# A change to a kernel

A Trainium2 kernel in raw Bass. Each change is traced through the code before it is run; then its result is given, and at the end why.

## The inputs

The reference program's inputs, by name, type and shape:

~~~text
x: float32 [2, 512, 128]
ctx_1024: float32 [2, 77, 128]
mask_BxS2_ik0: int32 [2, 77]
L0_xattn_Wq: float32 [128, 128]
L0_xattn_Wk: float32 [128, 128]
L0_xattn_Wv: float32 [128, 128]
L0_xattn_Wo: float32 [128, 128]
L0_ffn_ln1_w: float32 [128]
L0_ffn_ln1_b: float32 [128]
L0_ffn_q_w: float32 [128, 128]
L0_ffn_q_b: float32 [128]
L0_ffn_k_w: float32 [128, 128]
L0_ffn_k_b: float32 [128]
L0_ffn_v_w: float32 [128, 128]
L0_ffn_v_b: float32 [128]
L0_ffn_o_w: float32 [128, 128]
L0_ffn_o_b: float32 [128]
L0_ffn_ln2_w: float32 [128]
L0_ffn_ln2_b: float32 [128]
L0_ffn_router_w: float32 [128, 16]
L0_ffn_fc1_w: float32 [16, 128, 512]
L0_ffn_fc1_b: float32 [16, 512]
L0_ffn_fc2_w: float32 [16, 512, 128]
L0_ffn_fc2_b: float32 [16, 128]
L1_xattn_Wq: float32 [128, 512]
L1_xattn_Wk: float32 [128, 512]
L1_xattn_Wv: float32 [128, 512]
L1_xattn_Wo: float32 [512, 128]
L1_xattn_bo: float32 [128]
L1_ffn_Wqkv: float32 [384, 128]
L1_ffn_bqkv: float32 [384]
L1_ffn_Wo: float32 [128, 128]
L1_ffn_bo: float32 [128]
L1_ffn_g1: float32 [128]
L1_ffn_be1: float32 [128]
L1_ffn_g2: float32 [128]
L1_ffn_be2: float32 [128]
L1_ffn_Wg: float32 [8, 128]
L1_ffn_W1: float32 [8, 128, 512]
L1_ffn_b1: float32 [8, 512]
L1_ffn_W2: float32 [8, 512, 128]
L1_ffn_b2: float32 [8, 128]
L2_xattn_Wq: float32 [1024, 128]
L2_xattn_Wk: float32 [1024, 128]
L2_xattn_Wv: float32 [1024, 128]
L2_xattn_Wu: float32 [128, 1024]
L2_xattn_bu: float32 [128]
L2_xattn_qn_w: float32 [64]
L2_xattn_qn_b: float32 [64]
L2_xattn_kn_w: float32 [64]
L2_xattn_kn_b: float32 [64]
L2_ffn_norm1_w: float32 [128]
L2_ffn_norm2_w: float32 [128]
L2_ffn_wq: float32 [128, 128]
L2_ffn_wk: float32 [128, 128]
L2_ffn_wv: float32 [128, 128]
L2_ffn_wo: float32 [128, 128]
L2_ffn_router_w: float32 [128, 8]
L2_ffn_sh_gate: float32 [128, 256]
L2_ffn_sh_up: float32 [128, 256]
L2_ffn_sh_down: float32 [256, 128]
L2_ffn_e_gate: float32 [8, 128, 256]
L2_ffn_e_up: float32 [8, 128, 256]
L2_ffn_e_down: float32 [8, 256, 128]
L3_xattn_Wq: float32 [1024, 128]
L3_xattn_Wk: float32 [1024, 128]
L3_xattn_Wv: float32 [1024, 128]
L3_xattn_Wo: float32 [128, 1024]
L3_xattn_bo: float32 [128]
L3_ffn_gate_v: float32 [8, 128]
L3_ffn_gate_g: float32 [8]
L3_ffn_gate_b: float32 [8]
L3_ffn_w1_v: float32 [8, 512, 128]
L3_ffn_w1_g: float32 [8, 512]
L3_ffn_b1: float32 [8, 512]
L3_ffn_w2_v: float32 [8, 128, 512]
L3_ffn_w2_g: float32 [8, 128]
L3_ffn_b2: float32 [8, 128]
~~~

## The kernel

This version passes the check below. Parts that the changes do not touch are left out, as marked.

~~~python
from contextlib import ExitStack
import numpy as np
import concourse.bass as bass
from concourse import mybir
ALU = mybir.AluOpType
ACT = mybir.ActivationFunctionType
F32 = mybir.dt.float32
BF16 = mybir.dt.bfloat16
I32 = mybir.dt.int32
AX_X = mybir.AxisListType.X
P = 128
B = 2
S = 512
TB = S // P
NT = B * TB
KV = 77
BANK = 512
# ... lines 18 to 22 left out
HALF, CHUNKS = 8 * KV, 5
# ... lines 24 to 30 left out
MOE = [
    dict(E=16, C=4, act=ACT.Gelu, W=1028),
    dict(E=8, C=4, act=ACT.Relu, W=1028),
    dict(E=8, C=2, act=ACT.Silu, W=768),
    dict(E=8, C=4, act=ACT.Silu, W=1028),
]
# ... lines 37 to 42 stand in the diff
    p = np.arange(P)
    f = np.float32
    return {
        "ident": np.eye(P, dtype=f),
        "headmask": (p[:, None] // DS == np.arange(HS)).astype(f),
        "halfmask": (p[:, None] // 64 == np.arange(2)).astype(f),
        "later": np.triu(np.ones((P, P), f), 1) * f(-1e30),
        "before": np.triu(np.ones((P, P), f)),
        "firstness": np.broadcast_to(16.0 - np.arange(16, dtype=f), (P, 16)),
        "neghalf": np.full((P, 16), -0.5, f),
        "ones": np.ones((P, P), f),
# ... lines 54 to 59 stand in the diff
    row = lambda v: np.broadcast_to(v.reshape(1, -1), (P, v.size))
    blocks = dict(constants())
    blocks["ctxT"] = inp["ctx_1024"].transpose(2, 0, 1).reshape(P, B * KV)
    for l in range(4):
# ... lines 64 to 80 left out
        if l == 0:
# ... lines 82 to 87 left out
            blocks["m0_b2"] = inp[m + "fc2_b"]
        if l == 1:
            blocks["h_wqkv"] = inp[m + "Wqkv"].T
            blocks["h_wo"] = inp[m + "Wo"].T
# ... lines 92 to 97 stand in the diff
                blocks["s2_" + k[1] + "_w"] = inp[m + k]
            blocks["s2_norm1"], blocks["s2_norm2"] = col(inp[m + "norm1_w"]), col(inp[m + "norm2_w"])
            blocks["m2_router"] = inp[m + "router_w"]
        if l == 3:
# ... lines 102 to 108 left out
def expert_layout(inp):
    up = lambda w: w
    down = lambda w: w.reshape(w.shape[0], -1, P, P).transpose(0, 2, 1, 3).reshape(w.shape[0], P, -1)
    bias = lambda v: v.reshape(v.shape[0], 4, P).transpose(0, 2, 1)
# ... lines 113 to 120 left out
    out.append(np.concatenate([inp[m + "w1_v"].transpose(0, 2, 1), down(inp[m + "w2_v"].transpose(0, 2, 1)), bias(inp[m + "b1"])], 2))
    return out
def cuts(at):
    return [at[n][0] + at[n][2] for n in ("x0_wo", "m0_b2", "m1_b2", "m2_router", "m3_b2")]
# ... lines 125 to 131 stand in the diff
            return ctx.enter_context(nc.sbuf_tensor(name, shape, dt))
        def sem(name):
            return ctx.enter_context(nc.semaphore(name))
        def sems(names):
            return [sem(n) for n in names.split()]
        ends = cuts(at)
        held = sb("held", [P, ends[-1]])
        def w(name, lo=0, hi=None):
            a, r, c = at[name]
            return held[0:r, a + lo:a + (c if hi is None else hi)]
        x_res = sb("x_res", [P, NT * P])
        r_res = sb("r_res", [P, NT * P])
# ... lines 144 to 150 left out
        var = sb("var", [P, 4, 16])
        rstd = sb("rstd", [P, 4, 16])
        small = sb("small", [P, 4, 64])
        arena = sb("arena", [P, ARENA])
# ... lines 155 to 160 stand in the diff
        act_pad = sb("act_pad", [P, 4])
        psum = ctx.enter_context(nc.psum_tensor("psum", [P, 8 * BANK], F32))
        def bank(n, lo, hi, rows=P):
            return psum[0:rows, n * BANK + lo:n * BANK + hi]
# ... lines 165 to 173 left out
        X = take(dict(qT=8192, E=4 * CHUNKED, PT=3 * CHUNKED, sq=2048, xn=NT * P))
# ... lines 175 to 187 left out
        U = take(dict(P=16 * S, q=8 * S, k=8 * S, v0=TB * HS * 32, top=32, mp=48, rest=16, xn=S, lg=NT * 16, gap=32,
# ... lines 189 to 204 left out
        M = take(dict(h=2 * 2048, s=2048, w2n=1024, s2=8 * P, diag=8 * P, gv=P, gwT=8, ga=P, gb=P, gc=P,
                      m12=256, pre=256, tot=16, mk=256, gT=NT * P, gates=NT * 16))
        logits, xn_moe = U["lg"], values_out_all[:, 1280:1280 + NT * P]
        gates = M["gates"].rearrange("p (t e) -> p t e", t=NT)
# ... lines 209 to 212 left out
        D = take(dict(past_M=12032, w=2 * 1028, xin=4 * P, xe=2 * P, h=2 * 512, y=4 * P, back=16 * P, loc=256, slot=64))
        ranks, row_sums = D["xin"][:, 0:P], D["xin"][:, 2 * P:2 * P + 64]
        chosen = [D["back"][:, n * 1024:(n + 1) * 1024] for n in range(2)]
        W0 = [wexp[:, 0, :], wexp[:, 1, :], D["w"][:, 0:1028], D["w"][:, 1028:2056]]
# ... lines 217 to 224 left out
        a_ps, a_ok, w_ps, w_ok, vw_ps, vw_ok, pads_ok, bias_ok, ext_ok = sems(
            "a_ps a_ok w_ps w_ok vw_ps vw_ok pads_ok bias_ok ext_ok")
        sc_ps, e_sub, e_exp, e_inv, e_mul, pT_ps, pT_ok, y_ps, x_done = sems(
            "sc_ps e_sub e_exp e_inv e_mul pT_ps pT_ok y_ps x_done")
        a_stat, a_rstd, h0_ok, b_xn, s_xTp, s_xT, qkv_ps = sems(
            "a_stat a_rstd h0_ok b_xn s_xTp s_xT qkv_ps")
        ones_set, wide_set, pj_ps, hi_ok, v_in_ok = sems("ones_set wide_set pj_ps hi_ok v_in_ok")
        k_split, q_split, n_in = sems("k_split q_split n_in")
        part_out = [sem(f"part_out{n}") for n in range(B)]
        rep_in = [sem(f"rep_in{n}") for n in range(4)]
        top_in = [sem(f"top_in{n}") for n in range(2)]
        us_ps, us_ok, ut_ps, ut_ok, uo_ps, ov_ok, top_ok = sems("us_ps us_ok ut_ps ut_ok uo_ps ov_ok top_ok")
        t_ccT, t_ccS, t_y = sems("t_ccT t_ccS t_y")
        m_stat, m_rstd, m_xn, m_xTp, m_xT, lg_ps, lg_ok = sems("m_stat m_rstd m_xn m_xTp m_xT lg_ps lg_ok")
        g_sub, g_exp, g_m, g_loc, gate_ok, gT_ps, gT_ok, b2_ps, b2_ok = sems(
            "g_sub g_exp g_m g_loc gate_ok gT_ps gT_ok b2_ps b2_ok")
        w_in = [sem(f"w_in{n}") for n in range(2)]
        h_ps, h_ok, sg_ok, h2_ok, ye_ps, acc_ok, w2n_ok = sems("h_ps h_ok sg_ok h2_ok ye_ps acc_ok w2n_ok")
        n_sq, n_max, n_inv, n_pow, n_ok, n_gv, n_gvT, n_diag, n_row, n_s2 = sems(
            "n_sq n_max n_inv n_pow n_ok n_gv n_gvT n_diag n_row n_s2")
        w0_in = [sem(f"w0_in{n}") for n in range(4)]
        d_stored = [sem(f"d_stored{n}") for n in range(4)]
        d_back = [sem(f"d_back{n}") for n in range(4)]
# ... lines 248 to 253 stand in the diff
            return bass.ds(i * P + j * S, P)
        class Steps:
            def __init__(self, eng, semaphore):
                self.eng, self.sem, self.base, self.n, self.i, self.per = eng, semaphore, 0, 0, None, 0
# ... lines 258 to 261 left out
                self.base, self.n, self.i = self.base + trips * self.per, 0, None
            def then(self, instruction):
                self.n += 1
# ... lines 265 to 276 stand in the diff
        FIRST_HALF = [0, 16, 24, 40]
        FIRST_A, FIRST_W = [0, 4, 6, 6], [0, 4, 6, 10]
        KEYS_PS = [0, 1, 1, 2]
# ... lines 280 to 398 left out
        def load_count(l, e, side):
            before = 16 * (WB[l][side] + 1) - 8 * side
# ... lines 401 to 447 left out
        def _(sp):
# ... lines 449 to 481 left out
            def load_group(u, x):
# ... lines 483 to 485 left out
                for n in range(3):
                    rows = slice(24 * n, 24 * n + 24)
# ... lines 488 to 497 left out
            def selfattn(u):
                store_split(u, 0)
                sp.wait_ge(ones_set, u + 1)
# ... lines 501 to 515 left out
                                load(2, side, side)
            selfattn(0)
            sp.wait_ge(uo_ps, 4 * 2 * GROUPS)
            for side in range(2, 4):
# ... lines 520 to 532 stand in the diff
                    selfattn(1)
                else:
                    for side in range(2):
                        load(l, side, side)
                with sp.Fori(0, (n - 2) // 2) as i:
                    for side in range(2):
                        sp.wait_ge(ye_ps, i * 4 + (2 + KB[l] + 2 * side + 2))
                        load(l, i * 2 + (side + 2), side)
                if n % 2:
                    sp.wait_ge(ye_ps, 2 + KB[l] + 2 * (n - 2))
                    load(l, n - 1, 0)
            block_done(sp, 8)
            sp.dma_start(out.rearrange("(t p) d -> p t d", p=P),
                         x_res[:, :].rearrange("p (t d) -> p t d", d=P)).then_inc(stored, 16)
            sp.wait_ge(stored, 16)
        @block.gpsimd
        def _(pool):
# ... lines 550 to 644 left out
            def queues():
                pool.wait_ge(slots_ok, 1)
                for side in range(4):
                    pool.wait_ge(d_stored[side], 16 * (1 + E0 // 4))
                for g, n in returns():
                    pool.indirect_dma_start(
# ... lines 651 to 656 stand in the diff
                gv = small[0:8, 0, 33:34]
                step.then(pool.tensor_tensor(gv, gv, half[0:8, 0:1], ALU.pow))
                pool.tensor_tensor(gv, gv, w("m3_gate_g"), ALU.mult).then_inc(n_pow, 1)
            def row_norms3():
# ... lines 661 to 664 left out
            def experts3():
                pool.wait_ge(n_s2, 2)
                with pool.Fori(0, 4) as i:
                    for side in range(2):
                        pool.wait_ge(w_in[side], i * 16 + 16 * (WB[3][side] + 1))
# ... lines 670 to 675 left out
            for l in range(4):
# ... lines 677 to 680 left out
                    selfattn(l // 2)
                if l in (1, 3):
                    all_tokens(m_stat, MOE_AT[l] + 1, m_rstd)
                if l == 0:
# ... lines 685 to 690 stand in the diff
                elif l == 3:
                    router_norm3()
                    row_norms3()
                    experts3()
        @block.scalar
        def _(act):
            act.sem_inc(h_ok, 4)
            act.sem_inc(d_h, 2)
# ... lines 699 to 740 left out
            def xattn(l):
# ... lines 742 to 756 left out
                if l == 2:
                    def square(n):
# ... lines 759 to 880 left out
            def gating(l):
                E_ = MOE[l]["E"]
# ... lines 883 to 895 left out
            def turned_gates(l):
                E_ = MOE[l]["E"]
                act.wait_ge(gT_ps, [1, 2, 0, 3][l])
                act.activation(gatesT[0:E_, :], psum[0:E_, GB[l] * BANK:(GB[l] + 2) * BANK], ACT.Copy).then_inc(gT_ok, 1)
            def experts(l):
                m = MOE[l]
                n, func = m["E"], m["act"]
                def hidden(e, side, b):
                    if l == 2:
                        for c in range(2):
                            act.wait_ge(h_ps, e * 8 + (HPB[l] + 4 * b + c + 1))
                            act.wait_ge(h2_ok, e * 4 + (2 * b + c + 1))
                            act.activation(sg[:, b, c * BANK:(c + 1) * BANK], bank(c, 0, BANK), func).then_inc(sg_ok, 1)
                        return
                    for c in range(4):
                        act.wait_ge(h_ps, e * 8 + (HPB[l] + 4 * b + c + 1))
                        if c == 0:
                            act.wait_ge(ye_ps, e * 2 + (2 + KB[l] + b - 1))
                        kw = dict(bias=wexp[:, side, 1024 + c:1025 + c])
                        if l == 3:
                            if c == 0:
                                act.wait_ge(w2n_ok, e + 1)
                            kw["scale"] = s1_now[:, side, c:c + 1]
                        act.activation(hT[:, b, c * BANK:(c + 1) * BANK], bank(c, 0, BANK), func, **kw).then_inc(h_ok, 1)
                act.preload_act_table(func)
                hidden(0, 0, 0)
                hidden(0, 0, 1)
                if l == 2:
                    gating(l)
                    act.preload_act_table(func)
                hidden(1, 1, 0)
                if l != 2:
                    gating(l)
                hidden(1, 1, 1)
                with act.Fori(0, n // 2 - 1) as i:
                    for side in range(2):
                        for b in range(B):
                            hidden(i * 2 + (side + 2), side, b)
                if l == 2:
# ... lines 935 to 940 stand in the diff
                act.activation(M["gv"][0:8, :], w("m3_gate_v"), ACT.Square, accum_out=small[0:8, 0, 32:33]).then_inc(n_gv, 1)
                act.wait_ge(n_gvT, 1)
                act.activation(M["gwT"], bank(7, 0, 8), ACT.Copy).then_inc(n_gv, 1)
            def norm_rows3():
                for n in range(2):
                    act.wait_ge(n_row, n + 1)
                    act.activation(M["s2"][:, n * BANK:(n + 1) * BANK], bank(4 + n, 0, BANK), ACT.Copy).then_inc(n_s2, 1)
            def experts0():
                def activate(e, side, i):
                    act.wait_ge(d_H, e + 1)
                    act.wait_ge(w0_in[side], i * 16 + 16)
                    for c in range(4):
                        last = act.activation(D["h"][:, side % 2 * BANK + c * P:side % 2 * BANK + (c + 1) * P],
                                              bank(2 + side % 2, c * P, (c + 1) * P), ACT.Gelu,
                                              bias=W0[side][:, 1024 + c:1025 + c])
                    last.then_inc(d_h, 1)
# ... lines 957 to 965 left out
            for l in range(4):
# ... lines 967 to 969 left out
                elif l == 3:
                    norms3()
                    moe_input(l)
# ... lines 973 to 983 stand in the diff
            dve.sem_inc(h2_ok, 4)
            dve.sem_inc(acc_ok, 2)
            dve.sem_inc(d_xe, 2)
            dve.sem_inc(x_done, 2)
            dve.sem_inc(d_y, 2)
            for side in range(4):
                dve.sem_inc(d_stored[side], 16)
            def mask_term():
                dve.wait_ge(in_mask, 16)
                step.then(dve.tensor_copy(mask_f, mask_i[:, :, :].rearrange("p b n -> p (b n)")))
                mask = mask_f.rearrange("p (b n) -> p b n", b=B).unsqueeze(2).broadcast_to([P, B, 2, 4 * KV])
                dve.tensor_scalar(ext, mask, 1.0, MASKED, ALU.subtract, ALU.mult).then_inc(ext_ok, 1)
# ... lines 996 to 1027 left out
            def wide(v, n=TB):
                return v.unsqueeze(1).broadcast_to([P, n, P])
# ... lines 1030 to 1033 left out
            def centre_weights():
                held_in(dve, 3)
                for v in (by_head(w("x2_wq")), by_head(w("x2_wk"))):
                    step.then(dve.tensor_reduce(small[:, 1, 0:16], v, AX_X, ALU.add))
                    step.then(dve.tensor_scalar(small[:, 1, 16:32], small[:, 1, 0:16], 1.0 / 64, None, ALU.mult))
                    step.then(dve.tensor_tensor(v, v, small[:, 1, 16:32].unsqueeze(2).broadcast_to([P, 16, 64]),
                                                ALU.subtract))
                dve.memset(small[:, 1, 63:64], 0.0).then_inc(centred, 1)
# ... lines 1042 to 1212 left out
            def selfattn(u):
# ... lines 1214 to 1231 left out
                def projected(b):
                    r_, x_ = (v[:, b * S:(b + 1) * S] for v in (r_res, x_res))
# ... lines 1234 to 1243 left out
                def routed(b):
                    E_ = MOE[l]["E"]
# ... lines 1246 to 1273 left out
            def experts_input(l, src):
# ... lines 1275 to 1283 left out
                E_ = MOE[l]["E"]
# ... lines 1285 to 1297 left out
            def two_token():
# ... lines 1299 to 1332 left out
                for b in range(B):
                    r_ = r_res[:, b * S:(b + 1) * S]
# ... lines 1335 to 1339 left out
            def norms3():
# ... lines 1341 to 1343 left out
                dve.tensor_scalar(M["gv"][0:8, :], w("m3_gate_v"), small[0:8, 0, 33:34], None, ALU.mult).then_inc(n_pow, 1)
# ... lines 1345 to 1350 left out
            def top_mask(dst, src, n, shape):
                bc = lambda v: v.unsqueeze(2).broadcast_to(shape)
                best = small[:, 0, 0:NT] if n == 0 else small[:, 0, 8:16]
                first = small[:, 0, 16:24]
                step.then(dve.tensor_reduce(best, src, AX_X, ALU.max))
                step.then(dve.tensor_tensor(dst, src, bc(best), ALU.is_equal))
                step.then(dve.tensor_tensor(dst, dst, w("firstness", 0, shape[2]).unsqueeze(1).broadcast_to(shape), ALU.mult))
                step.then(dve.tensor_reduce(first, dst, AX_X, ALU.max))
                step.then(dve.tensor_tensor(dst, dst, bc(first), ALU.is_equal))
            def gating(l):
                E_ = MOE[l]["E"]
                shape = [P, NT, E_]
                n = NT * E_
                bc = lambda v: v.unsqueeze(2).broadcast_to(shape)
                t3 = lambda v: v[:, 0:n].rearrange("p (t e) -> p t e", e=E_)
# ... lines 1366 to 1377 stand in the diff
                    dve.tensor_tensor(G_, ga, gb, ALU.add).then_inc(gate_ok, 1)
                else:
                    m1, m2 = (M["m12"][:, k * n:k * n + n] for k in range(2))
                    top_mask(t3(m1), LG, 0, shape)
                    step.then(dve.scalar_tensor_tensor(M["gc"][:, 0:n], m1, FMIN, logits[:, 0:n], ALU.mult, ALU.add))
                    top_mask(t3(m2), gc, 1, shape)
                    dve.tensor_tensor(gc, LG, bc(small[:, 0, 0:NT]), ALU.subtract).then_inc(g_sub, 1)
# ... lines 1385 to 1388 left out
                if l == 0:
                    m12 = M["m12"].rearrange("p (k t e) -> p k t e", k=2, t=NT)
                    pre = M["pre"].rearrange("p (k t e) -> p k t e", k=2, t=NT)
# ... lines 1392 to 1394 left out
                    dve.tensor_tensor(M["tot"], pre[:, 0, NT - 1, :], m12[:, 0, NT - 1, :], ALU.add).then_inc(g_m, 1)
                    dve.wait_ge(g_loc, 1)
                    step.then(dve.scalar_tensor_tensor(M["mk"], bank(0, 0, 2 * n), float(CAPACITY), M["m12"], ALU.is_le, ALU.mult))
# ... lines 1398 to 1400 left out
                if l == 2:
                    step.then(dve.tensor_reduce(small[:, 0, 0:NT], gc, AX_X, ALU.max))
                    dve.tensor_tensor(gc, gc, bc(small[:, 0, 0:NT]), ALU.subtract).then_inc(g_sub, 1)
                    dve.wait_ge(g_exp, 3)
                    step.then(dve.tensor_tensor(M["ga"][:, 0:n], m1, m2, ALU.add))
                    step.then(dve.tensor_tensor(ga, ga, gc, ALU.mult))
                    step.then(dve.tensor_reduce(total, ga, AX_X, ALU.add))
                    step.then(dve.reciprocal(total, total))
                    step.then(dve.tensor_tensor(G_, ga, bc(total), ALU.mult))
# ... lines 1410 to 1415 stand in the diff
                dve.wait_ge(gate_ok, [1, 2, 0, 3][l])
                dve.tensor_tensor(acc[:, :], acc[:, :], psum[:, BB[l] * BANK:(BB[l] + 2) * BANK], ALU.add).then_inc(b2_ok, 1)
                dve.wait_ge(b2_ok, [1, 2, 0, 3][l])
            def gates0():
                E_ = E0
                n = NT * E_
                shape = [P, NT, E_]
                bc = lambda v: v.unsqueeze(2).broadcast_to(shape)
                ga = M["ga"][:, 0:n].rearrange("p (t e) -> p t e", e=E_)
                G_ = gates[:, :, 0:E_]
# ... lines 1426 to 1428 left out
                step.then(dve.tensor_tensor(q3(M["pre"]), q3(M["mk"]),
                                            w("queue").unsqueeze(1).broadcast_to([P, 2 * NT, E_]), ALU.mult))
                step.then(dve.tensor_tensor(M["pre"], M["pre"], D["loc"], ALU.add))
                step.then(dve.tensor_reduce(place, q3(M["pre"]), AX_X, ALU.add))
                dve.tensor_copy(slot_i[:, 0:16], place).then_inc(slots_ok, 1)
                step.then(dve.tensor_tensor(M["ga"], M["mk"][:, 0:n], M["mk"][:, n:2 * n], ALU.add))
                step.then(dve.tensor_tensor(M["ga"], M["ga"], M["gc"], ALU.mult))
# ... lines 1436 to 1439 left out
                dve.tensor_tensor(G_, ga, bc(total), ALU.mult).then_inc(gate_ok, 1)
                dve.wait_ge(gate_ok, 1)
                mk4 = M["mk"].rearrange("p (k t e) -> p k t e", k=2, t=NT)
                for k in range(2):
# ... lines 1444 to 1450 stand in the diff
                        return
                    for c in range(2):
                        dve.wait_ge(sg_ok, e * 4 + (2 + 2 * b + c + 1))
                        dve.wait_ge(h_ps, e * 8 + (HPB[l] + 4 * b + 2 + c + 1))
                        if c == 0:
                            dve.wait_ge(ye_ps, e * 2 + (2 + KB[l] + b - 1))
                        dve.tensor_tensor(hT[:, b, c * BANK:(c + 1) * BANK], sg[:, b, c * BANK:(c + 1) * BANK],
                                          bank(2 + c, 0, BANK), ALU.mult).then_inc(h2_ok, 1)
                def gather(e, side, b):
                    dve.wait_ge(ye_ps, e * 2 + (2 + KB[l] + b + 1))
                    dve.wait_ge(acc_ok, e * 2 + (2 + KB[l] + b - 1))
                    for t in range(TB):
                        a = acc[:, b * S + t * P:b * S + t * P + P]
                        last = dve.scalar_tensor_tensor(a, bank(4 + b, t * P, t * P + P),
                                                        gflat[:, bass.ds(e + (b * TB + t) * 16, 1)], a, ALU.mult, ALU.add)
                    last.then_inc(acc_ok, 1)
# ... lines 1467 to 1474 stand in the diff
                def features(e, side, i):
                    dve.wait_ge(d_T, e + 1)
                    dve.tensor_scalar(D["xe"][:, side % 2 * P:(side % 2 + 1) * P], bank(side % 2, 0, P),
                                      w("s0_ln2_w"), w("s0_ln2_b"), ALU.mult, ALU.add).then_inc(d_xe, 1)
                def answer(e, side, i):
                    dve.wait_ge(d_O, e + 1)
                    dve.wait_ge(d_stored[side], i * 16 + 16)
                    dve.tensor_copy(D["y"][:, side * P:(side + 1) * P], bank(4 + side % 2, 0, P)).then_inc(d_y, 1)
                def selected(e, side, i):
                    if not isinstance(e, int) or e > 1:
                        dve.wait_ge(d_T, e - 1)
# ... lines 1486 to 1507 left out
                        last = dve.scalar_tensor_tensor(a, D["back"][:, n * P:(n + 1) * P], D["slot"][:, 48 + n:49 + n], a,
                                                        ALU.mult, ALU.add)
# ... lines 1510 to 1514 left out
            def last_norm():
# ... lines 1516 to 1521 left out
                dve.tensor_tensor(x_res[:, :], x_res[:, :], r_res[:, :], ALU.add).then_inc(f_done, 1)
                dve.wait_ge(f_done, 1)
            for l in range(4):
                xattn(l)
                if l == 1:
                    two_token()
                elif l == 3:
                    moe_input(l)
# ... lines 1530 to 1540 stand in the diff
        def _(pe):
            pe.sem_inc(ye_ps, 2)
            ident = w("ident")
            mm, turn = pe.matmul, pe.transpose
            def prep(l):
                L = XATTN[l]
                G, NH, dh = L["G"], L["H"], L["dh"]
                wk, wv, wo, cT = (w(n) for n in (f"x{l}_wk", f"x{l}_wv", f"x{l}_wo", "ctxT"))
                keys, values, out_rows = prepared(l)
                held_in(pe, [0, 2, 3, 4][l])
# ... lines 1551 to 1556 stand in the diff
                    pe.wait_ge(centred, 1)
                    for b in range(B):
                        for n in range(2):
                            last = mm(bank(2 * b + n, 0, BANK, KV), cT[:, b * KV:(b + 1) * KV],
# ... lines 1561 to 1573 left out
                def slot(entry):
                    n = entry - (2 if l == 2 else 3)
                    if n >= 0:
                        kind, i = kinds[n], n % len(parts)
# ... lines 1578 to 1613 left out
            def xattn(l):
# ... lines 1615 to 1660 left out
                Q = qT_all.rearrange("p (b g t) -> p b g t", b=B, g=8)
                rows = halves_of(keys_of_tokens[:, 0:len(prep_parts(l)) * HALF], l)
                VW = halves_of(values_out_all[:, 0:len(prep_parts(l)) * CHUNKED], l, CHUNKED)
                def scores(n, at):
# ... lines 1665 to 1669 left out
                    for lo, hi, g in pieces(l == 2):
                        tokens = Q[:, b, 4 * half + g, i * P:(i + 1) * P] if l == 2 else xT_all[:, t * P:(t + 1) * P]
                        last = mm(psum[:, first + lo:first + hi], tokens, rows[:, b, half, lo:hi], start=True, stop=True)
                    if l == 0:
                        flat = ext[:, b].rearrange("p r n -> p (r n)")
                        for lo, hi, _ in pieces(False):
                            last = mm(psum[:, first + lo:first + hi], ident_bf[:, :], flat[:, lo:hi], start=False, stop=True,
                                      skip_group_check=True)
# ... lines 1678 to 1734 left out
            def selfattn(u):
# ... lines 1736 to 1759 left out
                def turned_scores(c, k):
# ... lines 1761 to 1767 left out
                    if u == 0:
                        last = mm(bank(first, lo, lo + P), later_bf[:, :], ident_bf[:, :], start=False, stop=True,
                                  skip_group_check=True)
# ... lines 1771 to 1792 left out
                def values(n):
# ... lines 1794 to 1801 left out
                    for j in range(4):
                        last = mm(psum[32 * j:32 * j + 32, 7 * BANK + lo:8 * BANK], v_wide[b][:, kt, 4 * g + j, :],
                                  p_self[:, n // 2 % 2, kt % 2, j, lo:S], start=(kt == 0), stop=(kt == TB - 1),
                                  skip_group_check=True)
# ... lines 1806 to 1818 left out
                    turn_tiles(t_bank("tokens", b), xn_moe, b, ut_ps)
                def router(b):
                    E_ = MOE[l]["E"]
# ... lines 1822 to 1875 left out
            def experts_input(l, src):
# ... lines 1877 to 1879 left out
                E_ = MOE[l]["E"]
# ... lines 1881 to 1903 left out
            def norms3():
                held_in(pe, 4)
                pe.wait_ge(n_pow, 2)
                turn(bank(7, 0, 8), M["gv"][0:8, :], ident[0:8, 0:8]).then_inc(n_gvT, 1)
# ... lines 1908 to 1913 left out
            def gating(l):
                E_ = MOE[l]["E"]
                if l == 0:
                    pe.wait_ge(g_m, 1)
                    mm(bank(0, 0, 256), w("before"), M["m12"], start=True, stop=True)
                    mm(bank(0, 0, 256), w("ones"), M["pre"], start=False, stop=True, skip_group_check=True)
                    mm(bank(0, P, 256), w("ones"), M["tot"].unsqueeze(1).broadcast_to([P, NT, E_]),
                       start=False, stop=True, skip_group_check=True).then_inc(g_loc, 1)
# ... lines 1922 to 1927 stand in the diff
                pe.wait_ge(gate_ok, n)
                for t in range(NT):
                    last = turn(psum[0:E_, GB[l] * BANK + t * P:GB[l] * BANK + (t + 1) * P], gates[:, t, 0:E_], ident)
                last.then_inc(gT_ps, 1)
            def biases(l):
                E_ = MOE[l]["E"]
                n = [1, 2, 0, 3][l]
                pe.wait_ge(gT_ok, n)
                for t in range(NT):
                    last = mm(psum[:, BB[l] * BANK + t * P:BB[l] * BANK + (t + 1) * P], gatesT[0:E_, t * P:(t + 1) * P],
                              w(f"m{l}_b2"), start=True, stop=True)
                last.then_inc(b2_ps, 1)
                if l == 0:
                    pe.wait_ge(b2_ok, n)
            def experts(l):
                m = MOE[l]
                C = m["C"]
                def hidden(e, side, b):
                    if b == 0:
                        pe.wait_ge(w_in[side], load_count(l, e, side))
                    for c in range(4):
                        if l != 2:
                            pe.wait_ge(h_ok, e * 8 + (HB[l] + 4 * b + c + 1))
                        elif c < 2:
                            pe.wait_ge(sg_ok, e * 4 + (2 * b + c + 1))
                        else:
                            pe.wait_ge(h2_ok, e * 4 + (2 * b + c - 2 + 3))
                        mm(bank(c, 0, BANK), wexp[:, side, c * P:(c + 1) * P], xT_all[:, b * S:(b + 1) * S],
                           start=True, stop=True).then_inc(h_ps, 1)
                def output(e, side, b):
                    if l == 2:
                        pe.wait_ge(h2_ok, e * 4 + (4 + 2 * b + 2))
                    else:
                        pe.wait_ge(h_ok, e * 8 + (4 + HB[l] + 4 * b + 4))
                    pe.wait_ge(acc_ok, e * 2 + (KB[l] + b + 1))
                    if l == 3:
                        pe.wait_ge(w2n_ok, e + 1)
                    for t in range(TB):
                        for c in range(C):
                            down = w2n[:, side, c * P:(c + 1) * P] if l == 3 else wexp[:, side, BANK + c * P:BANK + (c + 1) * P]
                            last = mm(bank(4 + b, t * P, (t + 1) * P), hT[:, b, c * BANK + t * P:c * BANK + (t + 1) * P], down,
                                      start=(c == 0), stop=(c == C - 1))
                    last.then_inc(ye_ps, 1)
                if l == 2:
                    pe.wait_ge(ut_ok, t_count(1, "tokens", B - 1))
                    pe.wait_ge(us_ok, s_count(1, "router", B - 1))
                else:
                    pe.wait_ge(m_xT, l + 1)
                    pe.wait_ge(lg_ok, l // 2 + 1)
                expert_order(pe, l, hidden, output, lambda late: gating(l) if late else None)
            def experts0():
# ... lines 1979 to 1985 left out
                def hidden(e, side, i):
                    pe.wait_ge(w0_in[side], i * 16 + 16)
                    pe.wait_ge(d_xe, e + 3)
                    pe.wait_ge(d_h, e + 1)
                    for c in range(4):
                        last = mm(bank(2 + side % 2, c * P, (c + 1) * P), W0[side][:, c * P:(c + 1) * P],
                                  D["xe"][:, side % 2 * P:(side % 2 + 1) * P], start=True, stop=True)
                    last.then_inc(d_H, 1)
                def output(e, side, i):
                    pe.wait_ge(d_h, e + 3)
                    pe.wait_ge(d_y, e + 1)
                    for c in range(4):
                        last = mm(bank(4 + side % 2, 0, P), D["h"][:, side % 2 * BANK + c * P:side % 2 * BANK + (c + 1) * P],
                                  W0[side][:, BANK + c * P:BANK + (c + 1) * P], start=(c == 0), stop=(c == 3))
                    last.then_inc(d_O, 1)
# ... lines 2001 to 2006 left out
            for l in range(4):
# ... lines 2008 to 2010 left out
                elif l == 3:
                    norms3()
                    moe_input(l)
# ... lines 2014 to 2024 stand in the diff
    inp = {k: np.asarray(v) for k, v in inputs.items()}
    blocks = layout(inp)
    at, first = {}, 0
    for name, block in blocks.items():
        at[name] = (first, block.shape[0], block.shape[1])
        first += block.shape[1]
    packed = np.zeros((P, first), np.float32)
    for name, block in blocks.items():
        a, rows, cols = at[name]
        packed[0:rows, a:a + cols] = block
    mask = np.ascontiguousarray(np.broadcast_to(np.tile(inp["mask_BxS2_ik0"], (1, 4)), (P, B, 4 * KV)))
    arrays = {"x": np.ascontiguousarray(inp["x"].reshape(B * S, P)), "mask": mask, "packed": packed}
# ... lines 2037 to 2049 stand in the diff
~~~

## The check

Each version is built for the chip and then run in the instruction-level simulator with its race detector on. The run must end, and the outputs must be finite and agree with the reference within bounds. A version can fail by a data race, a semaphore race, a deadlock, NaN or inf, wrong values, a read of memory that it has not written, or a refusal by the build. The simulator fills memory that was never written with NaN and refuses most reads of bytes that still belong to an earlier tile.

## Change 1, to the kernel above

~~~diff
--- before.py
+++ after.py
@@ -37,6 +37,7 @@
 CAPACITY = 2 * -(-B * S // 16)
 E0 = 16
 SLOTS = E0 * CAPACITY
+TILES1 = B * S // P + 8 - 1
 assert CAPACITY == P
 HS, DS = 16, 8
 def constants():
@@ -54,6 +55,15 @@
         "nought": np.zeros((P, CHUNKED - HALF), f),
         "places": np.broadcast_to(np.arange(1, P + 1, dtype=f), (P, P)),
         "queue": np.broadcast_to(np.arange(E0, dtype=f) * CAPACITY - 1, (P, E0)),
+    }
+def queue_constants():
+    e = np.arange(8)
+    wide = lambda v: np.broadcast_to(np.asarray(v, np.float32).reshape(1, -1), (P, np.size(v)))
+    return {
+        "r_steps": wide(P * e),
+        "r_ahead": wide(P * (e[None, :] < e[:, None])),
+        "r_within": wide(e[None, :] <= e[:, None]),
+        "r_tile": wide(np.arange(16)),
     }
 def layout(inp):
     col = lambda v: v.reshape(-1, 1)
@@ -92,6 +102,7 @@
             for k in ("bqkv", "bo", "g1", "be1", "g2", "be2"):
                 blocks["h_" + k] = row(inp[m + k])
             blocks["m1_router"] = inp[m + "Wg"].T
+            blocks.update(queue_constants())
             blocks["m1_b2"] = inp[m + "b2"]
         if l == 2:
             for k in ("wq", "wk", "wv", "wo"):
@@ -125,7 +136,7 @@
 def row_layout(inp):
     w1, w2 = inp["L3_ffn_w1_v"], inp["L3_ffn_w2_v"]
     return np.concatenate([w1.reshape(8, 4, P, P).transpose(0, 2, 1, 3).reshape(8, P, 4 * P), w2], 2)
-def program(nc, x, mask, packed, experts, rows, out, answers, parts_q, parts_k, at):
+def program(nc, x, mask, packed, experts, rows, zeros, out, answers, queued, parts_q, parts_k, at):
     ctx = ExitStack()
     with ctx:
         def sb(name, shape, dt=F32):
@@ -155,6 +166,7 @@
         pool_pad = sb("pool_pad", [P, 8])
         n_sum = sb("n_sum", [P, 40])
         slot_i = sb("slot_i", [P, 16], I32)
+        tile_e = sb("tile_e", [P, 16], I32)
         s1_now = sb("s1_now", [P, 2, 4])
         ident_bf = sb("ident_bf", [P, P], BF16)
         later_bf = sb("later_bf", [P, P], BF16)
@@ -248,6 +260,8 @@
         slots_ok, d_hot = sems("slots_ok d_hot")
         d_T, d_xe, d_H, d_h, d_O, d_y, d_done = sems("d_T d_xe d_H d_h d_O d_y d_done")
         f_stat, f_rstd, f_done = sems("f_stat f_rstd f_done")
+        cleared, tiles_ok, sent = sems("cleared tiles_ok sent")
+        q_in = [sem(f"q_in{n}") for n in range(4)]
         t1_e, t1_p, t1_av = sems("t1_e t1_p t1_av")
         block = ctx.enter_context(nc.Block())
         def tile(i, j):
@@ -265,12 +279,13 @@
                 instruction.then_inc(self.sem, 1)
                 at = self.base + self.n
                 self.eng.wait_ge(self.sem, at if self.i is None else self.i * self.per + at)
+        AFTER0, HELD0, STORED0, BACK0 = E0, 2 + E0, 16 * (1 + E0 // 4), 16 * 4
         GROUPS, TICKS, LEAD = 4 * B, 8 * 4 * B, 12
         ROWS = 72
-        KB = [2 * n for n in np.cumsum([0, 0, 8, 9, 8]).tolist()]
-        HB = [0, 0, 64, 64, 128]
+        KB = [2 * n for n in np.cumsum([0, 0, 0, 9, 8]).tolist()]
+        HB = [0, 0, 0, 0, 64]
         HPB = [4 * n for n in KB]
-        WB = [[0, 0], [0, 0], [4, 4], [9, 8]]
+        WB = [[0, 0], [0, 0], [0, 0], [5, 4]]
         GB, BB = [6, 6, 6, 6], [6, 6, 6, 6]
         XT = [2, 4, 2, 2]
         HALVES = [16, 8, 16, 16]
@@ -520,13 +535,36 @@
                 load0(side, side)
             for e in range(8):
                 sp.dma_start(rows3[:, e, :], rows[e]).then_inc(n_in, 16)
+            sp.dma_start(queued, zeros).then_inc(cleared, 16)
             with sp.Fori(0, E0 // 4 - 1) as i:
                 for k in range(4):
                     load_ahead(i * 4 + k, k)
                     store_answer(i * 4 + k, k)
             for k in range(4):
                 store_answer(E0 - 4 + k, k)
-            for l in range(1, 4):
+            def queues1():
+                def weights(j):
+                    e = sp.value_load(tile_e[0:1, j:j + 1], min_val=0, max_val=7)
+                    src = experts[1].rearrange("e p n -> p e n")[:, bass.ds(e, 1), :]
+                    sp.dma_start(W0[j % 4].unsqueeze(1), src).then_inc(w0_in[j % 4], 16)
+                def tokens(j):
+                    sp.dma_start(D["xin"][:, j % 4 * P:(j % 4 + 1) * P], queued[j * P:(j + 1) * P, :]).then_inc(q_in[j % 4], 16)
+                sp.wait_ge(tiles_ok, 1)
+                for j in range(4):
+                    weights(j)
+                sp.wait_ge(sent, 16 * NT)
+                for j in range(4):
+                    tokens(j)
+                for j in range(TILES1):
+                    if j + 4 < TILES1:
+                        sp.wait_ge(d_T, AFTER0 + j + 1)
+                        tokens(j + 4)
+                        sp.wait_ge(d_O, AFTER0 + j + 1)
+                        weights(j + 4)
+                    sp.wait_ge(d_y, HELD0 + j + 1)
+                    sp.dma_start(answers[j * P:(j + 1) * P, :], D["y"][:, j % 4 * P:(j % 4 + 1) * P]).then_inc(d_stored[j % 4], 16)
+            queues1()
+            for l in range(2, 4):
                 n = MOE[l]["E"] + (l == 2)
                 sp.wait_ge(ye_ps, 2 + KB[l])
                 if l == 2:
@@ -651,6 +689,18 @@
                         D["back"][:, n * P:(n + 1) * P], None, answers,
                         bass.IndirectOffsetOnAxis(ap=slot_i[:, n:n + 1], axis=0))\
                         .then_inc(d_back[g], 16)
+            def queues1():
+                pool.wait_ge(cleared, 16)
+                pool.wait_ge(m_xn, 2 + B)
+                pool.wait_ge(slots_ok, 2)
+                for t in range(NT):
+                    pool.indirect_dma_start(queued, bass.IndirectOffsetOnAxis(ap=slot_i[:, t:t + 1], axis=0),
+                                            r_res[:, t * P:(t + 1) * P], None).then_inc(sent, 16)
+                for side in range(4):
+                    pool.wait_ge(d_stored[side], STORED0 + 16 * len(range(side, TILES1, 4)))
+                for t in range(NT):
+                    pool.indirect_dma_start(D["back"][:, t * P:(t + 1) * P], None, answers,
+                                            bass.IndirectOffsetOnAxis(ap=slot_i[:, t:t + 1], axis=0)).then_inc(d_back[t // TB], 16)
             def router_norm3():
                 held_in(pool, 4)
                 pool.wait_ge(n_max, 2)
@@ -685,6 +735,7 @@
                     queues()
                 elif l == 1:
                     inverse_norms()
+                    queues1()
                     all_tokens(f_stat, 1, f_rstd)
                     for b in range(B):
                         rsqrt(rstd[0:KV, 1 + b, :], var[0:KV, 1 + b, :], kvar_ok, b + 1, krstd_ok)
@@ -935,6 +986,18 @@
                     for b in range(B):
                         hidden(n, 0, b)
                 act.preload_act_table(ACT.Exp)
+            def experts1():
+                turned_gates(1)
+                for j in range(TILES1):
+                    act.wait_ge(w0_in[j % 4], 16 * (E0 // 4 + j // 4 + 1))
+                    if j >= 2:
+                        act.wait_ge(d_O, AFTER0 + j - 1)
+                    act.wait_ge(d_H, AFTER0 + j + 1)
+                    for c in range(4):
+                        last = act.activation(D["h"][:, j % 2 * BANK + c * P:j % 2 * BANK + (c + 1) * P],
+                                              bank(2 + j % 2, c * P, (c + 1) * P), ACT.Relu,
+                                              bias=W0[j % 4][:, 1024 + c:1025 + c])
+                    last.then_inc(d_h, 1)
             def norms3():
                 held_in(act, 4)
                 block_done(act, 7)
@@ -973,11 +1036,13 @@
                     norm_rows3()
                 else:
                     selfattn(l // 2)
-                if l:
-                    experts(l)
-                else:
+                if l == 0:
                     gating(l)
                     experts0()
+                elif l == 1:
+                    experts1()
+                else:
+                    experts(l)
         @block.vector
         def _(dve):
             step = Steps(dve, dve_step)
@@ -1366,12 +1431,8 @@
                 LG, ga, gb, gc = t3(logits), t3(M["ga"]), t3(M["gb"]), t3(M["gc"])
                 G_ = gates[:, :, 0:E_]
                 total = small[:, 0, 24:32]
-                if l in (1, 3):
-                    dve.wait_ge(lg_ok, l // 2 + 1)
-                if l == 1:
-                    top_mask(ga, LG, 0, shape)
-                    dve.tensor_copy(G_, ga).then_inc(gate_ok, 1)
-                elif l == 3:
+                if l == 3:
+                    dve.wait_ge(lg_ok, 2)
                     top_mask(ga, LG, 0, shape)
                     step.then(dve.scalar_tensor_tensor(M["gc"][:, 0:n], M["ga"][:, 0:n], FMIN, logits[:, 0:n], ALU.mult, ALU.add))
                     top_mask(gb, gc, 1, shape)
@@ -1410,6 +1471,65 @@
                     step.then(dve.memset(gates[:, :, E_:E_ + 1], 1.0))
                 if l != 2:
                     add_biases(l)
+            def places1():
+                n, E_ = NT * 8, 8
+                shape = [P, NT, E_]
+                t3 = lambda v: v[:, 0:n].rearrange("p (t e) -> p t e", e=E_)
+                e8 = lambda v: v.rearrange("p (e k) -> p e k", k=8)
+                square = [P, 8, 8]
+                m, pre, ga = t3(M["m12"]), t3(M["pre"]), t3(M["ga"])
+                tiles_of, start = small[:, 0, 32:40], small[:, 0, 40:48]
+                ended = small[:, 1, 32:40]
+                dve.wait_ge(lg_ok, 1)
+                top_mask(m, t3(logits), 0, shape)
+                step.then(dve.memset(pre[:, 0, :], 0.0))
+                for t in range(1, NT):
+                    step.then(dve.tensor_tensor(pre[:, t, :], pre[:, t - 1, :], m[:, t - 1, :], ALU.add))
+                dve.tensor_tensor(M["tot"][:, 0:E_], pre[:, NT - 1, :], m[:, NT - 1, :], ALU.add).then_inc(g_m, 1)
+                dve.tensor_copy(gates[:, :, 0:E_], m).then_inc(gate_ok, 1)
+                dve.wait_ge(g_loc, 2)
+                step.then(dve.tensor_tensor(e8(M["mk"][:, 0:64]), bank(0, n, n + 8).unsqueeze(2).broadcast_to(square),
+                                            w("r_steps").unsqueeze(1).broadcast_to(square), ALU.is_gt))
+                step.then(dve.tensor_reduce(tiles_of, e8(M["mk"][:, 0:64]), AX_X, ALU.add))
+                each = tiles_of.unsqueeze(1).broadcast_to(square)
+                step.then(dve.tensor_tensor(e8(M["mk"][:, 64:128]), e8(w("r_ahead")), each, ALU.mult))
+                step.then(dve.tensor_reduce(start, e8(M["mk"][:, 64:128]), AX_X, ALU.add))
+                step.then(dve.tensor_tensor(ga, t3(bank(0, 0, n)), start.unsqueeze(1).broadcast_to(shape), ALU.add))
+                step.then(dve.tensor_tensor(ga, ga, m, ALU.mult))
+                step.then(dve.tensor_reduce(small[:, 0, 48:56], ga, AX_X, ALU.add))
+                dve.tensor_scalar(slot_i[:, 0:NT], small[:, 0, 48:56], 1.0, None, ALU.subtract).then_inc(slots_ok, 1)
+                step.then(dve.tensor_tensor(e8(M["mk"][:, 128:192]), e8(w("r_within")), each, ALU.mult))
+                step.then(dve.tensor_reduce(ended, e8(M["mk"][:, 128:192]), AX_X, ALU.add))
+                past = M["pre"][:, P:2 * P].rearrange("p (j e) -> p j e", e=8)
+                step.then(dve.tensor_tensor(past, ended.unsqueeze(1).broadcast_to([P, 16, 8]),
+                                            w("r_tile").unsqueeze(2).broadcast_to([P, 16, 8]), ALU.is_le))
+                step.then(dve.tensor_reduce(small[:, 1, 40:56], past, AX_X, ALU.add))
+                dve.tensor_scalar(tile_e[:, 0:16], small[:, 1, 40:56], 7.0, None, ALU.min).then_inc(tiles_ok, 1)
+            def experts1():
+                def features(j):
+                    dve.wait_ge(d_T, AFTER0 + j + 1)
+                    if j >= 2:
+                        dve.wait_ge(d_H, AFTER0 + j - 1)
+                    dve.tensor_copy(D["xe"][:, j % 2 * P:(j % 2 + 1) * P], bank(j % 2, 0, P)).then_inc(d_xe, 1)
+                def answer(j):
+                    dve.wait_ge(d_O, AFTER0 + j + 1)
+                    if j >= 4:
+                        dve.wait_ge(d_stored[j % 4], STORED0 + 16 * (j // 4))
+                    dve.tensor_copy(D["y"][:, j % 4 * P:(j % 4 + 1) * P], bank(4 + j % 2, 0, P)).then_inc(d_y, 1)
+                places1()
+                centre_weights()
+                dve.wait_ge(sent, 16 * NT)
+                add_biases(1)
+                features(0)
+                features(1)
+                for j in range(TILES1):
+                    if j + 2 < TILES1:
+                        features(j + 2)
+                    answer(j)
+                for b in range(B):
+                    r_ = r_res[:, b * S:(b + 1) * S]
+                    dve.wait_ge(d_back[b], BACK0 + 16 * TB)
+                    step.then(dve.tensor_tensor(r_, r_, D["back"][:, b * S:(b + 1) * S], ALU.add))
             def add_biases(l):
                 acc = r_res if l == 1 else x_res
                 dve.wait_ge(b2_ps, [1, 2, 0, 3][l])
@@ -1444,7 +1564,7 @@
                     step.then(dve.tensor_tensor(mk4[:, k], mk4[:, k], G_, ALU.mult))
                 step.then(dve.tensor_reduce(D["slot"][:, 48:64], q3(M["mk"]), AX_X, ALU.add))
             def experts(l):
-                acc = r_res if l == 1 else x_res
+                acc = x_res
                 gflat = M["gates"]
                 def product(e, side, b):
                     if l != 2:
@@ -1467,8 +1587,6 @@
                 def gates_ready(late):
                     if not late:
                         gating(l)
-                        if l == 1:
-                            centre_weights()
                 expert_order(dve, l, product, gather, gates_ready)
                 dve.wait_ge(acc_ok, 2 + KB[l + 1])
             def experts0():
@@ -1530,11 +1648,13 @@
                     norm_rows3()
                 else:
                     selfattn(l // 2)
-                if l:
-                    experts(l)
-                else:
+                if l == 0:
                     gating(l)
                     experts0()
+                elif l == 1:
+                    experts1()
+                else:
+                    experts(l)
                 if l == 1:
                     last_norm()
         @block.tensor
@@ -1551,6 +1671,9 @@
                 if l == 1:
                     pe.wait_ge(d_h, 2 + E0)
                     pe.wait_ge(d_y, 2 + E0)
+                elif l == 2:
+                    pe.wait_ge(d_y, HELD0 + TILES1)
+                    pe.wait_ge(b2_ok, 2)
                 elif l:
                     pe.wait_ge(acc_ok, 2 + KB[l])
                 if l == 2:
@@ -1922,6 +2045,48 @@
                 elif l != 2:
                     turned_gates(l)
                     biases(l)
+            def places1():
+                n = NT * 8
+                pe.wait_ge(g_m, 2)
+                mm(bank(0, n, n + 8), w("ones"), M["tot"][:, 0:8], start=True, stop=True)
+                mm(bank(0, 0, n), w("before"), M["m12"][:, 0:n], start=True, stop=True)
+                mm(bank(0, 0, n), w("ones"), M["pre"][:, 0:n], start=False, stop=True, skip_group_check=True).then_inc(g_loc, 1)
+            def experts1():
+                def turned(j):
+                    pe.wait_ge(q_in[j % 4], 16 * (j // 4 + 1))
+                    if j >= 2:
+                        pe.wait_ge(d_xe, HELD0 + j - 1)
+                    turn(bank(j % 2, 0, P), D["xin"][:, j % 4 * P:(j % 4 + 1) * P], ident).then_inc(d_T, 1)
+                def hidden(j):
+                    pe.wait_ge(w0_in[j % 4], 16 * (E0 // 4 + j // 4 + 1))
+                    pe.wait_ge(d_xe, HELD0 + j + 1)
+                    if j >= 2:
+                        pe.wait_ge(d_h, HELD0 + j - 1)
+                    for c in range(4):
+                        last = mm(bank(2 + j % 2, c * P, (c + 1) * P), W0[j % 4][:, c * P:(c + 1) * P],
+                                  D["xe"][:, j % 2 * P:(j % 2 + 1) * P], start=True, stop=True)
+                    last.then_inc(d_H, 1)
+                def output(j):
+                    pe.wait_ge(d_h, HELD0 + j + 1)
+                    if j >= 2:
+                        pe.wait_ge(d_y, HELD0 + j - 1)
+                    for c in range(4):
+                        last = mm(bank(4 + j % 2, 0, P), D["h"][:, j % 2 * BANK + c * P:j % 2 * BANK + (c + 1) * P],
+                                  W0[j % 4][:, BANK + c * P:BANK + (c + 1) * P], start=(c == 0), stop=(c == 3))
+                    last.then_inc(d_O, 1)
+                places1()
+                turned_gates(1)
+                biases(1)
+                pe.wait_ge(slots_ok, 2)
+                turned(0)
+                turned(1)
+                hidden(0)
+                for j in range(TILES1):
+                    if j + 2 < TILES1:
+                        turned(j + 2)
+                    if j + 1 < TILES1:
+                        hidden(j + 1)
+                    output(j)
             def turned_gates(l):
                 E_ = MOE[l]["E"]
                 n = [1, 2, 0, 3][l]
@@ -2014,11 +2179,13 @@
                     norm_rows3()
                 else:
                     selfattn(l // 2)
-                if l:
-                    experts(l)
-                else:
+                if l == 0:
                     gating(l)
                     experts0()
+                elif l == 1:
+                    experts1()
+                else:
+                    experts(l)
 def kernel(**inputs):
     import concourse.bacc as bacc
     from concourse.bass_utils import run_bass_kernel_spmd
@@ -2037,13 +2204,15 @@
     for l, e in enumerate(expert_layout(inp)):
         arrays[f"experts{l}"] = np.ascontiguousarray(e)
     arrays["rows"] = np.ascontiguousarray(row_layout(inp))
+    arrays["zeros"] = np.zeros((TILES1 * P, P), np.float32)
     nc = bacc.Bacc("TRN2", target_bir_lowering=False, num_devices=1)
     ap = {n: nc.dram_tensor(n, a.shape, mybir.dt.from_np(a.dtype), kind="ExternalInput").ap() for n, a in arrays.items()}
     out = nc.dram_tensor("out", (B * S, P), F32, kind="ExternalOutput").ap()
     answers = nc.dram_tensor("answers", (SLOTS, P), F32, kind="Internal").ap()
+    queued = nc.dram_tensor("queued", (TILES1 * P, P), F32, kind="Internal").ap()
     parts_q = nc.dram_tensor("parts_q", (2, B, 3 * P, S), BF16, kind="Internal").ap()
     parts_k = nc.dram_tensor("parts_k", (2, B, 3, 3 * P, S), BF16, kind="Internal").ap()
-    program(nc, ap["x"], ap["mask"], ap["packed"], [ap[f"experts{l}"] for l in range(4)], ap["rows"], out, answers,
-            parts_q, parts_k, at)
+    program(nc, ap["x"], ap["mask"], ap["packed"], [ap[f"experts{l}"] for l in range(4)], ap["rows"], ap["zeros"], out, answers,
+            queued, parts_q, parts_k, at)
     r = run_bass_kernel_spmd(nc, [arrays], core_ids=[0])
     return r.results[0]["out"].reshape(B, S, P)
~~~

### Trace

1. Hunks in order.
 - `TILES1 = 8 + 8 - 1 = 15`; `queue_constants` adds 8+64+64+16 = 152 columns to `held`, before `m1_b2`.
 - New `zeros` input, internal DRAM `queued` [1920, 128], SBUF `tile_e` [P,16], and semaphores `cleared`, `tiles_ok`, `sent`, `q_in[4]`.
 - `KB`, `HB`, `WB` lose layer 1's share. `AFTER0`=16, `HELD0`=18, `STORED0`=80, `BACK0`=64.
 - SP: clears `queued`; `queues1` loads weights by `tile_e`, loads token tiles and stores answers. Its dense loop starts at l=2.
 - Pool: 8 scatters into `queued` and 8 gathers into `D["back"]`.
 - ACT, DVE, PE: `experts1`, `places1`; banks 0 to 5 for tiles, 6 and 7 for biases. `prep(2)` gets new waits. `centre_weights` moves.

2. Rebased counters. `np.cumsum([0,0,0,9,8])` doubled gives KB = 0,0,0,18,34. Layer 2 has 9 experts × 2 batches = 18 increments of `ye_ps` and `acc_ok`, each starting at 2, so `ye_ps >= 20` for l=3 is right. HPB[3]=72 = 9×8. HB[3]=0, since layer 2 never increments `h_ok` and layer 1 no longer does. WB[3]=[5,4] is nine loads split over two sides. All agree.

3. Layer 0 leaves `d_T`, `d_H`, `d_O` at 16 (no initial increment) and `d_xe`, `d_h`, `d_y` at 2+16 = 18. Each `d_stored` is 16+4×16 = 80, each `w0_in` 64. The sixteen returns over four `d_back` leave 64 each if split evenly; the lines of `returns` are left out. These match the named bases.

4. Queue arithmetic. `before` is upper triangular with its diagonal, so the first product is an inclusive count over partitions; `ones` times `pre` adds earlier tiles: a 1-based rank. `tiles_of` counts k with count > 128k, the ceiling. `r_ahead` sums 128×tiles of smaller experts. After `ga * m` and the sum, 1 is subtracted. Example: expert 0 has 130 tokens, so 2 tiles; expert 1's first token gets 256+1-1 = 256. `ended[0]`=2, so tiles 0 and 1 give expert 0 and tile 2 gives 1. At most 15 tiles arise, so slots stay below 1920; `min 7` covers spare tiles. Top-1 gate is 1, as the removed `tensor_copy(G_, ga)` had it, so an unscaled answer plus bias is right.

5. Does the second `start=True` in bank 0 spoil the totals? `mm(bank(0, n, n + 8), ...)` writes columns 64:72, then `mm(bank(0, 0, n), ..., start=True)` clears the bank's bits. The Trainium skill's PSUM page says bits are cleared, not data, and nothing accumulates on 64:72 afterwards. The third product adds on 0:64, whose bits the second set. The totals survive.

6. Does the PE overwrite bank 0 under DVE's read? `pe.wait_ge(slots_ok, 2)` precedes `turned(0)`. DVE raises `slots_ok` after both PSUM reads, each passed through `step.then` with its wait. Banks 6 and 7: `gate_ok` 2, `gT_ok` 2, then `b2_ps`; DVE's add follows. Each of DVE's PSUM operations has just one PSUM input.

7. Tile pipeline, j=0: `turned(0)` waits `q_in[0]` 16; `features(0)` waits `d_T` 17; `hidden(0)` waits `w0_in[0]` 80 and `d_xe` 19; ACT waits `d_H` 17; `output(0)` waits `d_h` 19; `answer(0)` waits `d_O` 17.
 Middle, j=6: `turned(6)` waits `d_xe` 23 (feature 4 has read bank 0); `features(6)` waits `d_H` 21 (hidden 4 has read `xe`); `hidden(6)` waits `d_h` 23; ACT waits `d_O` 21; `output(6)` waits `d_y` 23; `answer(6)` waits `d_stored[2]` 96.
 Last, j=14: `q_in[2]` 64, `w0_in[2]` 128, `d_stored[2]` 128. Every two-slot and four-slot reuse has its reader's wait.

8. Can this stick? In iteration j PE does turned(j+2), hidden(j+1), output(j); DVE does features(j+2), answer(j). turned(j+2) needs feature j; hidden(j+1) needs feature j+1; both are earlier on DVE. SP reloads `xin` slot j after `d_T` j and weights after `d_O` j; both precede its store. The tokens and weights that PE needs, j+2 and j+1, were issued earlier by SP. No cycle. At the start, Pool needs `slots_ok` 2 and `cleared`; SP needs `tiles_ok`, then `sent` 128; DVE waits for `sent` only after raising both.

9. r_res: the scatters read it, then `add_biases(1)` writes it. `dve.wait_ge(sent, 16 * NT)` separates them with the full count of eight DMAs. `m_xn >= 2 + B` has its producers in left-out lines; `slots_ok` 2, reached through logits of the same input, also comes later than the normalised rows. Final adds wait `d_back` 64+64.

10. DRAM. Are eight scatters in flight into one `queued` a race? Their slots are a permutation of distinct rows, so the bytes are disjoint; the DMA page's warning on repeated indices does not apply. Whether a detector treats the whole declared access pattern as written is not shown. Clearing is ordered by `pool.wait_ge(cleared, 16)`, reads by `sent`. Unassigned rows hold zeros, never NaN. `answers` stores follow layer 0's gathers through DVE's waits; the gathers wait 80+64,64,64,48.

11. Arena. `D["w"]` starts at 12032, `back` at 16392, ending at 18440; M ends at 11672. U's logits begin at 19040. So M, D and logits are disjoint. `M["pre"][:, P:2 * P]` is rewritten after `g_loc` 2, and the product read only columns 0:64.

12. Removed waits. Layer 1's `ye_ps`/`acc_ok` ordering is replaced: SP's final `d_y` 33 precedes `load(2, ...)`, so `wexp` has been read by PE and ACT. `prep(2)` waits `d_y` 33 and `b2_ok` 2, covering banks 0 to 7; `d_y` implies `d_O` and `d_h`. `centre_weights` still raises `centred` before PE's `prep(2)` needs it.

13. Dynamic load: `src` is [128,1,1028] and `W0[j % 4].unsqueeze(1)` the same; `tile_e` is int32 with range 0 to 7, read after `tiles_ok`. It is a plain HWDGE load. `held` grows 608 bytes and `tile_e` 64; the total cannot be formed. `inverse_norms` now precedes work DVE awaits, and its body is left out.

14. Weighing: no printed line yields a fault. The riskiest access is the eight unordered scatters into `queued`; distinct slots from `places1` keep them disjoint, and `sent` 128 closes the read. Hidden bodies and the detector's treatment of scatters leave some doubt. The forecast is a pass, with a data race next.

Verdict before the run: it passes the check (chance of passing: 75 in 100).

### Result

The version passed the check. It also gave the right result on a Trainium2 chip.

## Why change 1 passed

A near version failed with a data race:

~~~text
PsumBankConflict: PSUM bank conflict (core 0): Activation READ(psum) and the earlier PE WRITE(psum) both use PSUM bank 2, partitions 0-31, and nothing orders them: the earlier instruction is PE instruction #1522 and engine Activation is only synchronized with PE instructions through #1519.
Prior Instruction I-7647 :  PE Matmult out=[dt.float32@psum_set+1408:[[4096, 128], [1, 128]]] in=[dt.float32@arena_set+14600:[[23680, 128], [1, 128]], dt.float32@wexp_set+384:[[2056, 128], [1, 128]]] start_tensor_calc=True stop_tensor_calc=True tile_size=(128, 128) tile_position=(0, 0)  update:S[d_H]++1
[cut]
~~~

From that version to this one (the hunks that bear on the fault; one other is left out):

~~~diff
--- before.py
+++ after.py
@@ -993,9 +993,10 @@
                     if j >= 2:
                         act.wait_ge(d_O, AFTER0 + j - 1)
+                    act.wait_ge(d_H, AFTER0 + j + 1)
                     for c in range(4):
-                        act.wait_ge(d_H, AFTER0 + 4 * j + c + 1)
-                        act.activation(D["h"][:, j % 2 * BANK + c * P:j % 2 * BANK + (c + 1) * P],
-                                       bank(2 + j % 2, c * P, (c + 1) * P), ACT.Relu,
-                                       bias=W0[j % 4][:, 1024 + c:1025 + c]).then_inc(d_h, 1)
+                        last = act.activation(D["h"][:, j % 2 * BANK + c * P:j % 2 * BANK + (c + 1) * P],
+                                              bank(2 + j % 2, c * P, (c + 1) * P), ACT.Relu,
+                                              bias=W0[j % 4][:, 1024 + c:1025 + c])
+                    last.then_inc(d_h, 1)
             def norms3():
                 held_in(act, 4)
@@ -2061,13 +2062,14 @@
                     pe.wait_ge(d_xe, HELD0 + j + 1)
                     if j >= 2:
-                        pe.wait_ge(d_h, HELD0 + 4 * (j - 1))
+                        pe.wait_ge(d_h, HELD0 + j - 1)
                     for c in range(4):
-                        mm(bank(2 + j % 2, c * P, (c + 1) * P), W0[j % 4][:, c * P:(c + 1) * P],
-                           D["xe"][:, j % 2 * P:(j % 2 + 1) * P], start=True, stop=True).then_inc(d_H, 1)
+                        last = mm(bank(2 + j % 2, c * P, (c + 1) * P), W0[j % 4][:, c * P:(c + 1) * P],
+                                  D["xe"][:, j % 2 * P:(j % 2 + 1) * P], start=True, stop=True)
+                    last.then_inc(d_H, 1)
                 def output(j):
+                    pe.wait_ge(d_h, HELD0 + j + 1)
                     if j >= 2:
                         pe.wait_ge(d_y, HELD0 + j - 1)
                     for c in range(4):
-                        pe.wait_ge(d_h, HELD0 + 4 * j + c + 1)
                         last = mm(bank(4 + j % 2, 0, P), D["h"][:, j % 2 * BANK + c * P:j % 2 * BANK + (c + 1) * P],
                                   W0[j % 4][:, BANK + c * P:BANK + (c + 1) * P], start=(c == 0), stop=(c == 3))
~~~

The easiest place to break is inside one tile. `hidden` puts four products into one bank, `bank(2 + j % 2, c * P, (c + 1) * P)`, and ScalarE reads that same bank.

The protection is one count per tile. PE does `last.then_inc(d_H, 1)` only after the fourth product, and ScalarE does `act.wait_ge(d_H, AFTER0 + j + 1)` before its first read. The Trainium skill's tensor-engine page says matmuls complete in program order, so the last one's increment covers all four. Back the other way, `pe.wait_ge(d_h, HELD0 + j - 1)` lets a bank be rewritten only after ScalarE's last chunk of tile j-2.

The near version counted each chunk: ScalarE waited `AFTER0 + 4 * j + c + 1`, so it could read chunk 0 while PE wrote chunks 1 to 3. The message fits. PE #1522 writes `psum_set+1408` = 2×512 + 384, chunk 3 of bank 2, with weights at `wexp_set+384`; ScalarE was synchronized only through #1519, likely chunk 0. Weight slot 0 means j is a multiple of 4, likely 0.

The deciding rule is in the message (same bank, same partitions, nothing orders them). The PSUM page agrees: disjoint columns of one bank × quadrant still collide. The near version on a chip: not run.

The trace in hindsight. Step 7 decided it: it runs `d_H` once per tile (17 for j=0) with the two-slot waits, and recounting gives its 23, 21, 96, 64 and 128. It did not say that ScalarE and PE share a bank within a tile, the risk the near run exposed; step 14 named the scatters instead. The pass settles that the checker did not flag those scatters, that the build found space, and that `inverse_norms`, which now stands before `queues1` on Pool, did not stall the run. Steps 3, 9 and 13 leaned on left-out lines (`returns`, the producers of `m_xn`, the body of `inverse_norms`).

To carry over. When a producer fills one PSUM bank in column chunks and another engine reads it, check that the reader's wait covers the last chunk written to that bank, not only the chunk it reads.
